# A change to a kernel

A Trainium2 kernel in raw Bass. Each change is traced through the code before it is run; then its result is given, and at the end why.

## The inputs

From the reference program:

~~~python
kernel_name = 'mk_decoder_postln_d1_seqx_r4_81aeb2'
~~~

The reference program's inputs, by name, type and shape:

~~~text
x: float32 [8, 112, 256]
ctx_1024: float32 [8, 375, 256]
mask_1x1xSxS2_ik0: int32 [1, 1, 112, 375]
L0_attn_w_qkv: float32 [256, 3072]
L0_attn_w_out: float32 [1024, 256]
L0_attn_b_out: float32 [256]
L0_xattn_Wq: float32 [256, 256]
L0_xattn_bq: float32 [256]
L0_xattn_Wk: float32 [256, 256]
L0_xattn_bk: float32 [256]
L0_xattn_Wv: float32 [256, 256]
L0_xattn_bv: float32 [256]
L0_xattn_Wo: float32 [256, 256]
L0_xattn_bo: float32 [256]
L0_ffn_up: float32 [8, 512, 256]
L0_ffn_gate: float32 [8, 512, 256]
L0_ffn_down: float32 [8, 256, 512]
L0_ffn_router: float32 [8, 256]
L0_ffn_w_up_s: float32 [512, 256]
L0_ffn_w_gate_s: float32 [512, 256]
L0_ffn_w_down_s: float32 [256, 512]
~~~

## The kernel

This version passes the check below. Parts that the changes do not touch are left out, as marked.

~~~python
from contextlib import ExitStack
import concourse.bass as bass
from concourse import mybir
dt = mybir.dt
F32, F32R, BF16, I32, U32 = dt.float32, dt.float32r, dt.bfloat16, dt.int32, dt.uint32
ALU = mybir.AluOpType
ACT = mybir.ActivationFunctionType
AX = mybir.AxisListType
B, S, C = 8, 112, 256
KC = C // 128
H = 16
D1 = 64
INNER = H * D1
G1 = 4
S2 = 375
KT = 3
SK = S2 // KT
D2 = C // H
VP = 32
E, HID = 8, 512
HT = HID // 128
T = B * S
TILE = 128
ROUTED_TILES = (T - E) // TILE + E
EPS = 1e-5
MASKED = 1e30
STRIPS = 4
GROUPS = H // STRIPS
SLOTS = B * GROUPS
RING = 2 * STRIPS
FEWEST_TILES = -(-T // TILE)
EXTRA_TILES = ROUTED_TILES - FEWEST_TILES
PAIRS = B // 2
NT = T // TILE
S_PAIR = 2 * S
WARM = 3
def build(nc, a, out):
    ctx = ExitStack()
    with ctx:
        def sb(name, shape, d=F32):
            return ctx.enter_context(nc.sbuf_tensor(name, shape, d))
        def sem(name):
            return ctx.enter_context(nc.semaphore(name))
        def sems(name, n):
            return [sem(f"{name}_{j}") for j in range(n)]
        bank = [ctx.enter_context(nc.psum_tensor(f"bank{j}", [128, 512], F32)) for j in range(8)]
        slots_x = nc.dram_tensor("slots_x", (ROUTED_TILES * TILE, C), F32, kind="Internal").ap()
        slots_s = nc.dram_tensor("slots_s", (ROUTED_TILES * TILE, C + 1), F32, kind="Internal").ap()
        ident = sb("ident", [128, 128])
        minus_half = sb("minus_half", [128, 1])
        xres = sb("xres", [128, NT, C])
        x2T = sb("x2T", [128, KC, T])
# ... lines 53 to 66 left out
        UG, DN = KC * 2 * HID, HT * C
        ARENA = E * (UG + DN)
        arena = sb("arena", [128, ARENA])
        top = [0]
        def carve(n):
            top[0] += n
            assert top[0] <= ARENA
            return arena[:, top[0] - n:top[0]]
# ... lines 75 to 84 left out
        nm1 = sb("nm1", [S, H])
        rs1 = sb("rs1", [S, H])
        rc1 = sb("rc1", [S, H])
        mid = sb("mid", [128, 1, 2 * KC * S2])
        ctxT = mid[:, 0, :].rearrange("p (b k n) -> p b k n", b=2, k=KC)
        kT2 = sb("kT2", [128, 2, KC, S2])
        qz = sb("qz", [128, 2, KC, 2, 2, S])
        v2_all = sb("v2", [128, 2 * KT * H * VP])
        v2 = v2_all[0:SK, :].rearrange("p (b k h d) -> p b k h d", b=2, k=KT, h=H)
        qscale = sb("qscale", [128, 2, S_PAIR])
        parity = sb("parity", [128, 2])
        x1T = sb("x1T", [128, KC, T])
        p2_all = sb("p2", [128, RING * S2])
        p2 = [p2_all[0:S, j * S2:(j + 1) * S2] for j in range(RING)]
        pT_all = sb("pT2", [128, RING * KT * S])
        pT2 = pT_all[:, :].rearrange("p (r t n) -> p r t n", r=RING, t=KT)
        nm2 = sb("nm2", [S, H])
        oT2 = sb("oT2", [128, 4, S])
        o2 = sb("o2", [S, C])
        rc2 = sb("rc2", [S, H])
        on2T = x1T
        mask_i = sb("mask_i", [S, S2], I32)
        mask0 = sb("mask0", [S, S2])
        allm = sb("allm", [S, 1])
        anym = sb("anym", [S, 1])
        anyw = oT2[0:S, :, :].rearrange("p k n -> p (k n)")[:, 0:128]
        bias = mask0
        p1 = [p2_all[0:S, j * G1 * S:(j + 1) * G1 * S].rearrange("p (k n) -> p k n", k=G1) for j in range(4)]
        pT1 = [pT_all[0:S, j * G1 * S:(j + 1) * G1 * S].rearrange("p (k n) -> p k n", k=G1) for j in range(4)]
        SH = 4 * TILE
        hTs = pT_all[:, 0:HT * SH].rearrange("p (k n) -> p k n", k=HT)
        gs = pT_all[:, HT * SH:(HT + 1) * SH]
        routerT = sb("routerT", [128, KC, E])
        upto = qscale[:, 0, 0:128]
        ones = sb("ones", [128, 128])
        used = qz[:, 0].rearrange("p m a j n -> p (m a j n)")
        logit, top8, onehot, incl, fills, pos = (
            used[:, j * NT * E:(j + 1) * NT * E].rearrange("p (b e) -> p b e", e=E) for j in range(6))
        fills = fills.rearrange("p b e -> p (b e)").rearrange("p (e b) -> p e b", e=E)
        cnt = used[:, 6 * NT * E:6 * NT * E + (NT + 1) * E].rearrange("p (b e) -> p b e", e=E)
        tidx = sb("tidx", [128, NT, 8], U32)
        ntile = used[:, 784:784 + E]
        ends = used[:, 800:800 + E + 1]
        slotf = used[:, 768:768 + NT]
        slot = sb("slot", [128, NT], U32)
        steps7 = sb("steps7", [128, 7])
        eidx = sb("eidx", [128, E])
        tiles_i = sb("tiles_i", [1, ROUTED_TILES])
        past = used[0:1, 512:512 + ROUTED_TILES * (E - 1)].rearrange("p (t e) -> p t e", e=E - 1)
        expertf = sb("expertf", [1, ROUTED_TILES])
        expert = sb("expert", [1, ROUTED_TILES], I32)
        taken = sb("taken", [1, EXTRA_TILES])
        extraf = sb("extraf", [1, 1])
        extra_i = sb("extra_i", [1, 1], I32)
        spent = kT2[:, :, :, :].rearrange("p b k n -> p (b k n)")
        xs = spent[:, 0:C]
        xsT = spent[:, C:2 * C].rearrange("p (k n) -> p k n", k=KC)
        lgT = mid[0:E, 0, 0:T]
        hr = mid[:, 0, 0:HID]
        hrT = spent[:, 2 * C:2 * C + HID].rearrange("p (k n) -> p k n", k=HT)
        gr = p2_all[:, 2 * C:2 * C + HID]
        zr = p2_all[:, 0:C]
        shared_r = p2_all[:, 4 * C:5 * C + 1]
        fin = [p2_all[:, j * C:(j + 1) * C] for j in (6, 7)]
        ysh = v2_all[:, 0:NT * (C + 1)].rearrange("p (b n) -> p b n", b=NT)
        mv3 = used[:, 640:642]
        st3 = used[:, 704:710]
        ve3 = used[:, 816:818]
        rs3 = used[:, 832:834]
        pause = sem("pause")
        consts = sem("consts")
        w_loaded = {n: sem(f"w_{n}") for n in ("out", "x", "small", "mask", "shared")}
        w_qk, w_v = sems("w_qk", 8), sems("w_v", 2)
# ... lines 158 to 183 left out
        y2, st2, ag2, ve2, rstd2, x2_done = (sem(n) for n in ("y2", "st2", "ag2", "ve2", "rstd2", "x2_done"))
        x2t_pe, x2t_sb = sem("x2t_pe"), sem("x2t_sb")
        lgt_sb = sem("lgt_sb")
        s_logit, s_route, s_incl, s_eload = sem("s_logit"), sem("s_route"), sem("s_incl"), sem("s_eload")
        sh_gu, sh_g, sh_h, sh_y, sh_ysb = (sem(n) for n in ("sh_gu", "sh_g", "sh_h", "sh_y", "sh_ysb"))
        scattered, tokens, shared_out = sem("scattered"), sem("tokens"), sem("shared_out")
# ... lines 190 to 195 left out
        PE_S2, PE_V2, PE_M2 = bank[0:STRIPS], bank[5], bank[6]
        PE_T2 = (bank[4], bank[7], PE_S2[0], PE_S2[1])
        PE_L2 = PE_S2[2]
        def head1(g, n):
            return 2 * G1 * (g // 2) + 2 * n + g % 2
        ROUTE_ONEHOT, ROUTE_SLOTS, ROUTE_EXPERTS = 4, 13 + NT, 19 + NT
        def routed_tiles(eng):
            eng.wait_ge(s_route, ROUTE_EXPERTS)
            return eng.value_load(extra_i[0:1, 0:1], min_val=0, max_val=EXTRA_TILES) + FEWEST_TILES
        def width(grp):
            return min(SH, T - grp * SH)
        block = ctx.enter_context(nc.Block())
        @block.sync
        def _(sp):
# ... lines 210 to 221 left out
            sp.dma_start(cols[:, 0, :], a["bq"]).then_inc(w_loaded["small"], 16)
            sp.dma_start(cols[:, 1, :], a["bk"]).then_inc(w_loaded["small"], 16)
            sp.dma_start(routerT[:], a["router"]).then_inc(w_loaded["small"], 16)
            for j, n in enumerate(("wq", "wk", "wv", "wo")):
                sp.dma_start(wx[:, j], a[n]).then_inc(w_loaded["small"], 16)
            for p in range(2):
                sp.dma_start(ctxT[:, p], a["ctxT"][p]).then_inc(ctx_loaded[p], 16)
            sp.dma_start(ugs[:], a["ug"][E]).then_inc(w_loaded["shared"], 16)
            sp.dma_start(dns[:], a["dn"][E]).then_inc(w_loaded["shared"], 16)
            sp.wait_ge(consts, 3)
            for t in range(ROUTED_TILES):
                sp.dma_start(slots_x[t * TILE:(t + 1) * TILE, :], blank[:, 0:C]).then_inc(zeroed, 16)
            for t in range(ROUTED_TILES):
                sp.dma_start(slots_s[t * TILE:(t + 1) * TILE, :], blank[:]).then_inc(zeroed, 16)
            def load_ctx(b):
                sp.wait_ge(v_pe, (b - 2) * KT + KT)
                sp.dma_start(ctxT[:, b % 2], a["ctxT"][b]).then_inc(ctx_loaded[b % 2], 16)
# ... lines 239 to 245 left out
            def load_tile(t):
                sp.dma_start(xs, slots_x[bass.ds(t * TILE, TILE), :]).then_inc(xs_loaded, 16)
            def load_shared(t):
                sp.dma_start(shared_r, slots_s[bass.ds(t * TILE, TILE), :]).then_inc(shared_in, 16)
            sp.wait_ge(scattered, 16 * NT)
            load_tile(0)
# ... lines 252 to 270 left out
        def _(g):
            g.memset(ident[:], 0.0).then_inc(consts, 1)
            g.memset(minus_half[:], -0.5).then_inc(consts, 1)
            g.memset(blank[:, 0:C], 0.0)
# ... lines 275 to 293 left out
            def root(p, done):
                g.tensor_tensor(rstd[:, p:p + 1], veps[:, p:p + 1], minus_half[:], ALU.pow).then_inc(done, 1)
# ... lines 296 to 304 left out
            def add_bo(t):
                g.wait_ge(x1_done, t + 1)
                if t < 2:
                    g.wait_ge(y1, NT)
                else:
                    g.wait_ge(y2, t - 1)
                g.tensor_tensor(xb[:, t % 2], xres[:, t], rows[:, 2], ALU.add).then_inc(xb2, 1)
# ... lines 312 to 321 left out
            g.wait_ge(s_route, ROUTE_SLOTS)
            g.wait_ge(zeroed, 16 * 2 * ROUTED_TILES)
            g.wait_ge(x2_done, NT)
            for b in range(NT):
                g.indirect_dma_start(slots_x, bass.IndirectOffsetOnAxis(slot[:, b:b + 1], 0), xres[:, b], None).then_inc(scattered, 16)
            g.wait_ge(pv2, SLOTS)
            g.iota(ysh[:, :, C:C + 1], pattern=[[TILE, NT]], base=0, channel_multiplier=1,
                   allow_small_or_imprecise_dtypes=True).then_inc(tokens, 1)
            g.wait_ge(tokens, 1)
            for b in range(NT):
# ... lines 332 to 335 left out
            def root3(t, p):
                g.wait_ge(ve3s, t + 1)
                g.tensor_tensor(rs3[:, p:p + 1], ve3[:, p:p + 1], minus_half[:], ALU.pow).then_inc(rstd3, 1)
            def to_out(t, p):
                g.wait_ge(done3, t + 1)
                g.sem_inc(pause, 1)
                g.indirect_dma_start(flat, bass.IndirectOffsetOnAxis(ids[:, p:p + 1], 0), fin[p], None,
                                     bounds_check=T - 1, oob_is_err=False).then_inc(stored, 16)
# ... lines 344 to 349 left out
        def _(pe):
            def project_qk(n):
# ... lines 352 to 363 left out
                J = PE_J1[n % 2]
# ... lines 365 to 400 left out
            def turn(g, b):
                if b == 0:
                    pe.wait_ge(consts, 4)
                pe.wait_ge(norm1, b * 4 + (g + 1))
                if b * 4 + g >= 1:
                    pe.wait_ge(pt1, b * 4 + g)
                for n in range(G1):
                    mm = pe.transpose(PE_T1[0:S, n * S:(n + 1) * S], p1[g][:, n, :], ident[0:S, 0:S])
                mm.then_inc(turn1, 1)
# ... lines 410 to 422 left out
            def out1(t):
                pe.wait_ge(ot1[1], t + 2)
                pe.wait_ge(ot1[0], t + 2)
                if t == 0:
                    pe.wait_ge(w_loaded["out"], 16)
                    pe.wait_ge(prep, 7)
                else:
                    pe.wait_ge(y1, t)
                for k in range(8):
                    mm = pe.matmul(PE_W1[:, 0:C], oT1[:, k, t * TILE:(t + 1) * TILE], wout[:, k, :], start=(k == 0), stop=(k == 7))
                mm.then_inc(wout1, 1)
            def turn_x1(t, M=PE_M2):
                pe.wait_ge(x1_done, t + 1)
                for k in range(KC):
                    mm = pe.transpose(M[:, k * TILE:(k + 1) * TILE], xres[:, t, k * 128:(k + 1) * 128], ident[:])
                mm.then_inc(x1t_pe, 1)
            def project_q(i, M=PE_M2):
                pe.wait_ge(x1t_sb, 5 if i == 1 else min(-(-(i + 1) * S_PAIR // TILE), NT))
                for m in range(KC):
                    for k in range(KC):
                        mm = pe.matmul(M[:, m * S_PAIR:(m + 1) * S_PAIR], wx[:, 0, k, m * 128:(m + 1) * 128],
                                       x1T[:, k, i * S_PAIR:(i + 1) * S_PAIR], start=(k == 0), stop=(k == KC - 1))
                mm.then_inc(q_pe, 1)
            def project_k(m, b, M=PE_M2):
                if m == 0:
                    pe.wait_ge(ctx_loaded[b % 2], (b // 2 + 1) * 16)
                for k in range(KC):
                    mm = pe.matmul(M[:, 0:S2], wx[:, 1, k, m * 128:(m + 1) * 128], ctxT[:, b % 2, k, :],
                                   start=(k == 0), stop=(k == KC - 1))
                mm.then_inc(k_pe, 1)
            def project_v(t, b, M=PE_M2):
                for k in range(KC):
                    mm = pe.matmul(M[0:SK, 0:C], ctxT[:, b % 2, k, t * SK:(t + 1) * SK], wx[:, 2, k, :],
                                   start=(k == 0), stop=(k == KC - 1))
                mm.then_inc(v_pe, 1)
            def between1(b, c):
                J = PE_J1[c % 2]
# ... lines 460 to 493 left out
            for b in range(B):
# ... lines 495 to 513 left out
                if b == 1:
                    pe.wait_ge(prep, 5)
                    pe.matmul(PE_W1[:, 0:S], anyw, ident[0:S, 0:S], start=True, stop=True).then_inc(q_any, 1)
            def score2(n):
                b, g = n // GROUPS, n % GROUPS
# ... lines 519 to 523 left out
                else:
                    pe.wait_ge(max2, n * STRIPS)
                if g == 0:
                    pe.wait_ge(q_sb, b // 2 + 1)
# ... lines 528 to 534 left out
            def turn2_(n, r):
                pe.wait_ge(exp2, n * STRIPS + r + 1)
                if n == 0 and r == 0:
                    pe.wait_ge(pt1, 4 * B)
                elif n == 0 and r == 1:
                    pe.wait_ge(y1, NT)
                elif r == 0:
                    pe.wait_ge(pt2_act, n * 3 - 2)
                elif r == 1:
                    pe.wait_ge(pt2_act, n * 3 - 1)
                elif n + 1 < SLOTS:
                    pe.wait_ge(max2, (n + 1) * STRIPS + r - 1)
                i = n * STRIPS + r
                for t in range(KT):
                    mm = pe.transpose(PE_T2[r][0:SK, t * S:(t + 1) * S], p2[i % RING][:, t * SK:(t + 1) * SK], ident[0:S, 0:S])
                mm.then_inc(turn2, 1)
            def value2(n):
                b, g = n // GROUPS, n % GROUPS
                pe.wait_ge(pt2_act, n * 3 + 3)
                pe.wait_ge(pt2_dve, n + 1)
                if g == 0:
                    pe.wait_ge(v_sb, b * KT + KT)
                    if b == 0:
                        pe.wait_ge(ot1[0], B)
                    else:
                        pe.wait_ge(ot2, b)
                for t in range(KT):
                    for r in range(STRIPS):
                        mm = pe.matmul(PE_V2[VP * r:VP * r + VP, g * S:(g + 1) * S], v2[:, b % 2, t, g * STRIPS + r, :],
                                       pT2[0:SK, (n * STRIPS + r) % RING, t, :], start=(t == 0), stop=(t == KT - 1))
                mm.then_inc(pv2, 1)
            def turn_o(b, M=PE_M2):
                pe.wait_ge(ot2, b + 1)
                for n in range(4):
                    mm = pe.transpose(M[0:S, n * 128:(n + 1) * 128], oT2[:, n, :], ident[:])
                mm.then_inc(on_pe, 1)
            def turn_on(b, M=PE_M2):
                pe.wait_ge(on_sb, b + 1)
                for k in range(KC):
                    mm = pe.transpose(M[:, k * S:(k + 1) * S], o2[:, k * 128:(k + 1) * 128], ident[0:S, 0:S])
                mm.then_inc(ont_pe, 1)
            def out2(t):
                pe.wait_ge(ont_sb, t + 2)
                for k in range(KC):
                    mm = pe.matmul(PE_M2[:, 0:C], on2T[:, k, t * TILE:(t + 1) * TILE], wx[:, 3, k, :], start=(k == 0), stop=(k == KC - 1))
                mm.then_inc(wo_pe, 1)
            def turn_x2(t, M=PE_L2):
                pe.wait_ge(x2_done, t + 1)
                for k in range(KC):
                    mm = pe.transpose(M[:, k * TILE:(k + 1) * TILE], xres[:, t, k * 128:(k + 1) * 128], ident[:])
                mm.then_inc(x2t_pe, 1)
# ... lines 586 to 604 left out
            def between(n, place):
                b, g = n // GROUPS, n % GROUPS
                if place == 1:
                    pe.wait_ge(max2, n * STRIPS + 3)
                if b == 0:
                    between_first(g, place)
# ... lines 611 to 644 left out
            def lent_banks_back(n):
# ... lines 646 to 651 left out
                if g == 2 and b >= 3:
                    pe.wait_ge(x2t_sb, b - 2)
                if g == 3 and b + 1 < B:
                    pe.wait_ge(v_sb, (b + 1) * KT + 1)
# ... lines 656 to 661 left out
                    turn2_(n - 1, 1)
                between(n, 0)
                if n >= 1:
                    turn2_(n - 1, 2)
                    turn2_(n - 1, 3)
                between(n, 1)
                between(n, 2)
                if n >= 2:
                    value2(n - 2)
            turn2_(SLOTS - 1, 0)
            turn2_(SLOTS - 1, 1)
            turn_x2(NT - 2)
            turn2_(SLOTS - 1, 2)
            turn2_(SLOTS - 1, 3)
            value2(SLOTS - 2)
            def logits_t(t, n, bk):
                pe.wait_ge(x2t_sb, t + n)
                for k in range(KC):
                    mm = pe.matmul(bk[0:E, 0:n * TILE], routerT[:, k, :], x2T[:, k, t * TILE:(t + n) * TILE],
                                   start=(k == 0), stop=(k == KC - 1))
                mm.then_inc(s_logit, 1)
            def shared(n, part):
                if part == 0 and n >= 2:
                    pe.wait_ge(sh_h, n - 1)
                grp, m = n // HT, n % HT
                for k in range(KC):
                    mm = pe.matmul(bank[2 + 2 * (n % 2) + part][:, 0:width(grp)], ugs[:, k, part * HID + m * 128:part * HID + (m + 1) * 128],
                                   x2T[:, k, grp * SH:grp * SH + width(grp)], start=(k == 0), stop=(k == KC - 1))
                mm.then_inc(sh_gu, 1)
            def shared_down(grp):
                pe.wait_ge(sh_h, (grp + 1) * HT)
                for n in range(width(grp) // TILE):
                    t = grp * 4 + n
                    if t >= 2:
                        pe.wait_ge(sh_ysb, t - 1)
                    for m in range(HT):
                        mm = pe.matmul(bank[6 + t % 2][:, 0:C], hTs[:, m, n * TILE:(n + 1) * TILE], dns[:, m, :],
                                       start=(m == 0), stop=(m == HT - 1))
                    mm.then_inc(sh_y, 1)
            pe.wait_ge(w_loaded["shared"], 32)
            value2(SLOTS - 1)
            logits_t(0, 4, bank[0])
            pe.wait_ge(y2, NT - 1)
            turn_o(B - 1)
            logits_t(4, 2, bank[1])
            turn_on(B - 1)
            shared(0, 0)
            out2(NT - 1)
            shared(0, 1)
            shared(1, 0)
            pe.wait_ge(y2, NT)
            turn_x2(NT - 1, PE_M2)
            shared(1, 1)
            logits_t(NT - 1, 1, bank[7])
            for t in range(NT):
                if t in (0, NT - 1):
                    pe.wait_ge(lgt_sb, 2 if t == 0 else 3)
                mm = pe.transpose(bank[6][:, t * E:(t + 1) * E], lgT[:, t * TILE:(t + 1) * TILE], ident[0:E, 0:E])
            mm.then_inc(s_logit, 1)
            shared(2, 0)
            shared(2, 1)
            pe.wait_ge(s_route, ROUTE_ONEHOT)
            pe.matmul(bank[1][:, 0:NT * E], upto, onehot.rearrange("p b e -> p (b e)"), start=True, stop=True)
            pe.matmul(bank[1][:, NT * E:2 * NT * E], ones[:], onehot.rearrange("p b e -> p (b e)"),
                      start=True, stop=True).then_inc(s_incl, 1)
            for n in (3, 4):
                shared(n, 0)
                shared(n, 1)
            shared_down(0)
            for n in (5, 6):
                shared(n, 0)
                shared(n, 1)
            tiles = routed_tiles(pe)
            XB, GB, UB, HB, YB = bank[0], bank[2], bank[4], bank[1], bank[6]
            def head_tile(t, first):
                pe.wait_ge(xs_loaded, t * 16 + 16)
                if not first:
                    pe.wait_ge(xst_sb, t)
                for k in range(KC):
                    mm = pe.transpose(XB[:, k * 128:(k + 1) * 128], xs[:, k * 128:(k + 1) * 128], ident[:])
                mm.then_inc(xst_pe, 1)
            def gate(t, e, first):
                pe.wait_ge(xst_sb, t + 1)
                if not first:
                    pe.wait_ge(g_sb, t)
                for k in range(KC):
                    mm = pe.matmul(GB[:, :], xsT[:, k, :], arena[:, bass.ds(e[k], HID)], start=(k == 0), stop=(k == KC - 1))
                mm.then_inc(gu_pe, 1)
            def up(t, e):
                for k in range(KC):
                    mm = pe.matmul(UB[:, :], xsT[:, k, :], arena[:, bass.ds(e[KC + k], HID)], start=(k == 0), stop=(k == KC - 1))
                mm.then_inc(gu_pe, 1)
            def turn_h(t, first):
                pe.wait_ge(h_sb, t + 1)
                if not first:
                    pe.wait_ge(ht_sb, t)
                for m in range(HT):
                    mm = pe.transpose(HB[:, m * 128:(m + 1) * 128], hr[:, m * 128:(m + 1) * 128], ident[:])
                mm.then_inc(ht_pe, 1)
            def down(t, e, first):
                pe.wait_ge(ht_sb, t + 1)
                if first:
                    pe.wait_ge(sh_ysb, NT)
                else:
                    pe.wait_ge(sum3, t)
                for m in range(HT):
                    mm = pe.matmul(YB[:, 0:C], hrT[:, m, :], arena[:, bass.ds(e[m], C)], start=(m == 0), stop=(m == HT - 1))
                mm.then_inc(yr_pe, 1)
            def of_expert(t, offsets):
                e = pe.value_load(expert[0:1, bass.ds(t, 1)], min_val=0, max_val=E - 1)
                return [pe.snap(e * (UG + DN) + o) for o in offsets]
            def gates_ups(t):
                return of_expert(t, [part * HID + k * 2 * HID for part in range(2) for k in range(KC)])
            def downs(t):
                return of_expert(t, [UG + m * C for m in range(HT)])
# ... lines 777 to 786 left out
            def step(t, first, last):
                e = gates_ups(t + 1)
                gate(t + 1, e, False)
                d = downs(t)
                turn_h(t, first)
                up(t + 1, e)
                if not last:
                    head_tile(t + 2, False)
                down(t, d, first)
# ... lines 796 to 803 left out
        def _(act):
            def evac_v(c, b):
                act.wait_ge(v1_pe, 2 * b + c + 1)
                if b >= 2:
                    act.wait_ge(pv1[1], b - 1)
                act.activation(v1[b % 2][:, 512 * c:512 * (c + 1)], PE_J1[c][0:S, :], ACT.Copy).then_inc(v1_sb, 1)
            def exps(g, b):
                act.wait_ge(max1, b * 4 + (g + 1))
                if b >= 1:
                    act.wait_ge(turn1, b * 4 + (g - 3))
                for n in range(G1):
                    h = G1 * g + n
                    e = act.activation(p1[g][:, n, :], PE_S1[g % 2][0:S, n * S:(n + 1) * S], ACT.Exp,
                                       bias=nm1[:, h:h + 1], accum_out=rs1[:, h:h + 1])
                e.then_inc(exp1[g], 1)
            def evac_o(half, b):
                act.wait_ge(pv1[half], b + 1)
                act.activation(oT1[:, 4 * half:4 * half + 4, b * S:(b + 1) * S],
                               PE_U1[half][:, 0:4 * S].rearrange("p (k n) -> p k n", k=4), ACT.Copy).then_inc(ot1[half], 1)
            def evac_k(m, b, J=PE_M2):
                act.wait_ge(k_pe, b * KC + (m + 1))
                act.activation(kT2[:, b % 2, m, :], J[:, 0:S2], ACT.Identity, bias=cols[:, 1, m:m + 1]).then_inc(k_sb, 1)
            def evac_x1(t, M=PE_M2):
                act.wait_ge(x1t_pe, t + 1)
                act.activation(x1T[:, :, t * TILE:(t + 1) * TILE], M[:, 0:KC * TILE].rearrange("p (k n) -> p k n", k=KC),
                               ACT.Copy).then_inc(x1t_sb, 1)
            def evac_on(b):
                act.wait_ge(ont_pe, b + 1)
                act.activation(on2T[:, :, b * S:(b + 1) * S], PE_M2[:, 0:KC * S].rearrange("p (k n) -> p k n", k=KC),
                               ACT.Copy).then_inc(ont_sb, 1)
            def evac_x2(t, M=PE_L2):
                act.wait_ge(x2t_pe, t + 1)
                act.activation(x2T[:, :, t * TILE:(t + 1) * TILE], M[:, 0:KC * TILE].rearrange("p (k n) -> p k n", k=KC),
                               ACT.Copy).then_inc(x2t_sb, 1)
            act.dma_start(xT[:, 0], a["xT"][:, 0]).then_inc(xT_loaded[0], 16)
            for c in range(2):
# ... lines 840 to 861 left out
            def exps2(n, r):
                i = n * STRIPS + r
                act.wait_ge(max2, i + 1)
                act.activation(p2[i % RING], p2[i % RING], ACT.Exp, bias=nm2[:, i % H:i % H + 1], scale=-1.0).then_inc(exp2, 1)
            def evac_pt(n, r):
                i = n * STRIPS + r
                act.wait_ge(turn2, i + 1)
                if n >= 2:
                    act.wait_ge(pv2, n - 1)
                act.activation(pT2[0:SK, i % RING], PE_T2[r][0:SK, 0:KT * S].rearrange("p (k n) -> p k n", k=KT),
                               ACT.Copy).then_inc(pt2_act, 1)
            def before_exps(n):
                b, g = n // GROUPS, n % GROUPS
                if b == 0 and g >= 2:
                    evac_x1(g + 2)
                if g == 1 and 1 <= b < B - 1:
                    evac_k(0, b + 1)
# ... lines 879 to 895 left out
                    evac_pt(n - 1, 0)
                exps2(n, 0)
                if n >= 1:
                    evac_pt(n - 1, 1)
                exps2(n, 1)
                between(n, 0)
                if n >= 1:
                    evac_pt(n - 1, 2)
                exps2(n, 2)
                between(n, 1)
                exps2(n, 3)
            evac_pt(SLOTS - 1, 0)
            evac_pt(SLOTS - 1, 1)
            evac_x2(NT - 2)
            evac_pt(SLOTS - 1, 2)
            def evac_logits(n, t0, t1, bk):
                act.wait_ge(s_logit, n)
                act.activation(lgT[:, t0 * TILE:t1 * TILE], bk[0:E, 0:(t1 - t0) * TILE], ACT.Copy).then_inc(lgt_sb, 1)
            def shared_silu(n):
                act.wait_ge(sh_gu, 2 * n + 1)
                if n >= 1:
                    act.wait_ge(sh_h, n)
                act.activation(gs[:, 0:width(n // HT)], bank[2 + 2 * (n % 2)][:, 0:width(n // HT)], ACT.Silu).then_inc(sh_g, 1)
            evac_logits(1, 0, 4, bank[0])
            evac_on(B - 1)
            evac_logits(2, 4, NT - 1, bank[1])
            shared_silu(0)
            evac_x2(NT - 1, PE_M2)
            for n in range(1, 2 * HT):
                shared_silu(n)
            def tile_silu(t, first):
                act.wait_ge(gu_pe, t * 2 + 1)
                if not first:
                    act.wait_ge(h_sb, t)
                act.activation(gr[:], bank[2][:], ACT.Silu).then_inc(g_sb, 1)
            def evac_h(t, first):
                act.wait_ge(ht_pe, t + 1)
                if not first:
                    act.wait_ge(yr_pe, t)
                act.activation(hrT, bank[1][:].rearrange("p (k n) -> p k n", k=HT), ACT.Copy).then_inc(ht_sb, 1)
            tiles = routed_tiles(act)
            tile_silu(0, True)
            tile_silu(1, False)
# ... lines 939 to 944 left out
        def _(v):
            def evac_qk(n):
                i, u = n // 8, n % 8
                v.wait_ge(qk_pe, n + 1)
                if i >= 2:
                    v.wait_ge(scores1[3], 2 * i - 2)
                dst = (qT if u < 4 else kT)[i % 2][:, 2 * (u % 4):2 * (u % 4) + 2, :]
                v.tensor_scalar(dst, PE_J1[n % 2][:, 0:2 * S_PAIR].rearrange("p (k n) -> p k n", k=2),
                                D1 ** -0.5 if u < 4 else 1.0, None, ALU.mult).then_inc(qk_sb, 1)
            def rowmax(g, b):
                v.wait_ge(scores1[g], b + 1)
                if b >= 1:
                    v.wait_ge(exp1[g], b)
                v.tensor_reduce(nm1[:, G1 * g:G1 * g + G1], PE_S1[g % 2][0:S, 0:G1 * S].rearrange("p (k n) -> p k n", k=G1),
                                AX.X, ALU.max, negate=True).then_inc(max1, 1)
            def normalise(g, b):
                c = slice(G1 * g, G1 * g + G1)
                v.wait_ge(exp1[g], b + 1)
                v.reciprocal(rc1[:, c], rs1[:, c]).then_inc(rcp1, 1)
                v.wait_ge(rcp1, b * 4 + (g + 1))
                v.tensor_tensor(p1[g], p1[g], rc1[:, c].unsqueeze(2).to_broadcast([S, G1, S]), ALU.mult).then_inc(norm1, 1)
            def evac_pt(g, b):
                v.wait_ge(turn1, b * 4 + (g + 1))
                if b >= 1:
                    v.wait_ge(pv1[g // 2], b)
                v.tensor_copy(pT1[g], PE_T1[0:S, 0:G1 * S].rearrange("p (k n) -> p k n", k=G1)).then_inc(pt1, 1)
            def layernorm_a(src, done, added, b, p, sy, ss, sa, sv):
                v.wait_ge(done, b + 1)
                v.wait_ge(added, b + 1)
                v.tensor_tensor(ybuf[:, p], src, xb[:, p], ALU.add).then_inc(sy, 1)
                v.wait_ge(sy, b + 1)
                v.bn_stats(stats[:, p], ybuf[:, p]).then_inc(ss, 1)
                v.wait_ge(ss, b + 1)
                v.sem_inc(pause, 1)
                v.bn_aggr(mv[:, p], stats[:, p]).then_inc(sa, 1)
                v.wait_ge(sa, b + 1)
                v.tensor_scalar(veps[:, p:p + 1], mv[:, p, 1:2], EPS, None, ALU.add).then_inc(sv, 1)
            def ln1_a(t):
                layernorm_a(PE_W1[:, 0:C], wout1, xb1, t, t % 2, y1, st1, ag1, ve1)
            def ln1_b(t):
                p = t % 2
                v.wait_ge(rstd1, t + 1)
                v.tensor_scalar(xres[:, t], ybuf[:, p], mv[:, p, 0:1], rstd[:, p:p + 1], ALU.subtract, ALU.mult).then_inc(x1_done, 1)
            def mask_bias():
                v.wait_ge(w_loaded["mask"], 16)
                v.tensor_scalar(mask0[:], mask_i[:], 0.0, None, ALU.is_equal).then_inc(prep, 1)
                v.wait_ge(prep, 1)
                v.tensor_reduce(allm[:], mask0[:], AX.X, ALU.min).then_inc(prep, 1)
                v.wait_ge(prep, 2)
                v.tensor_scalar(anym[:], allm[:], -1.0, 1.0, ALU.mult, ALU.add).then_inc(prep, 1)
                v.wait_ge(prep, 3)
                v.wait_ge(consts, 5)
                v.tensor_scalar(anyw, ones[0:S, :], anym[:], None, ALU.mult).then_inc(prep, 1)
                v.tensor_scalar(bias[:], mask0[:], anym[:], MASKED, ALU.mult, ALU.mult).then_inc(prep, 1)
            def query_scale():
                v.wait_ge(q_any, 1)
                v.wait_ge(consts, 4)
                v.tensor_reduce(parity[:], ident[:].rearrange("p (a two d) -> p two a d", two=2, d=D2), AX.XY, ALU.add).then_inc(prep, 1)
                v.wait_ge(prep, 6)
                for par in range(2):
                    last = v.tensor_scalar(qscale[:, par].rearrange("p (j n) -> p j n", j=2),
                                           PE_W1[:, 0:S].unsqueeze(1).to_broadcast([128, 2, S]),
                                           parity[:, par:par + 1], -D2 ** -0.5, ALU.mult, ALU.mult)
                last.then_inc(prep, 1)
            def evac_q(i, M=PE_M2):
                v.wait_ge(q_pe, i + 1)
                if i == 0:
                    v.wait_ge(prep, 7)
                if i >= 2:
                    v.wait_ge(scores2, (2 * i - 2) * GROUPS)
                for m in range(KC):
                    last = v.scalar_tensor_tensor(out=qz[:, i % 2, m].rearrange("p a j n -> p a (j n)"),
                                                  in0=M[:, m * S_PAIR:(m + 1) * S_PAIR].unsqueeze(1).to_broadcast([128, 2, S_PAIR]),
                                                  scalar=cols[:, 0, m:m + 1], in1=qscale[:], op0=ALU.add, op1=ALU.mult)
                last.then_inc(q_sb, 1)
            def evac_v(t, b, M=PE_M2):
                v.wait_ge(v_pe, b * KT + (t + 1))
                v.tensor_tensor(v2[:, b % 2, t, :, 0:D2], M[0:SK, 0:C].rearrange("p (h d) -> p h d", h=H),
                                rows[0:SK, 1, :].rearrange("p (h d) -> p h d", h=H), ALU.add).then_inc(v_sb, 1)
# ... lines 1024 to 1066 left out
            def mask_and_max(n, r):
                i = n * STRIPS + r
                v.wait_ge(scores2, n + 1)
                if i >= RING:
                    v.wait_ge(turn2, i - RING + 1)
                v.sem_inc(pause, 1)
                v.tensor_tensor_reduce(p2[i % RING], PE_S2[r][0:S, 0:S2], bias[:], 1.0, 3e38, ALU.add, ALU.min,
                                       accum_out=nm2[:, i % H:i % H + 1]).then_inc(max2, 1)
            def evac_pt2(n):
                i = n * STRIPS + STRIPS - 1
                v.wait_ge(turn2, i + 1)
                if n >= 2:
                    v.wait_ge(pv2, n - 1)
                v.tensor_copy(pT2[0:SK, i % RING], PE_T2[STRIPS - 1][0:SK, 0:KT * S].rearrange("p (k n) -> p k n", k=KT)).then_inc(pt2_dve, 1)
            def evac_ot(b):
                v.wait_ge(pv2, GROUPS * (b + 1))
                if b >= 1:
                    v.wait_ge(on_pe, b)
                v.tensor_copy(oT2[:], PE_V2[:, 0:4 * S].rearrange("p (k n) -> p k n", k=4)).then_inc(ot2, 1)
            def normalise2(b, M=PE_M2):
                o = M[0:S, :].rearrange("p (h d) -> p h d", h=H)
                v.wait_ge(on_pe, b + 1)
                v.reciprocal(rc2[:].unsqueeze(2), o[:, :, D2:D2 + 1]).then_inc(rc_done, 1)
                v.wait_ge(rc_done, b + 1)
                v.tensor_tensor(o2[:].rearrange("p (h d) -> p h d", h=H), o[:, :, 0:D2],
                                rc2[:].unsqueeze(2).to_broadcast([S, H, D2]), ALU.mult).then_inc(on_sb, 1)
            def ln2_a(t):
                layernorm_a(PE_M2[:, 0:C], wo_pe, xb2, t, t % 2, y2, st2, ag2, ve2)
            def ln2_b(t):
                p = t % 2
                v.wait_ge(rstd2, t + 1)
                v.tensor_scalar(xres[:, t], ybuf[:, p], mv[:, p, 0:1], rstd[:, p:p + 1], ALU.subtract, ALU.mult).then_inc(x2_done, 1)
# ... lines 1099 to 1135 left out
            ln2_b(NT - 2)
            evac_pt2(SLOTS - 1)
            evac_ot(B - 1)
            normalise2(B - 1)
            ln2_a(NT - 1)
            ln2_b(NT - 1)
            def shared_product(k):
                v.wait_ge(sh_g, k + 1)
                v.wait_ge(sh_gu, 2 * k + 2)
                v.tensor_tensor(hTs[:, k % HT, 0:width(k // HT)], gs[:, 0:width(k // HT)], bank[3 + 2 * (k % 2)][:, 0:width(k // HT)], ALU.mult).then_inc(sh_h, 1)
            n = [0]
            def chain(ins):
                n[0] += 1
                ins.then_inc(s_route, 1)
                v.wait_ge(s_route, n[0])
            v.wait_ge(s_logit, 3)
            v.tensor_copy(lgT[:, (NT - 1) * TILE:T], bank[7][0:E, 0:TILE]).then_inc(lgt_sb, 1)
            shared_product(0)
            v.wait_ge(s_logit, 4)
            chain(v.tensor_copy(logit, bank[6][:, 0:NT * E].rearrange("p (b e) -> p b e", b=NT)))
            for b in range(NT):
                m = v.max(top8[:, b], logit[:, b])
            chain(m)
            for b in range(NT):
                m = v.max_index(tidx[:, b], top8[:, b], logit[:, b])
            chain(m)
            v.wait_ge(consts, 9)
            chain(v.tensor_tensor(onehot, eidx[:].unsqueeze(1).to_broadcast([128, NT, E]),
                                  tidx[:, :, 0:1].to_broadcast([128, NT, E]), ALU.is_equal))
            assert n[0] == ROUTE_ONEHOT
            shared_product(1)
            v.wait_ge(s_incl, 1)
            chain(v.tensor_copy(incl, bank[1][:, 0:NT * E].rearrange("p (b e) -> p b e", b=NT)))
            v.memset(cnt[:, 0, :], 0.0)
            chain(v.memset(ends[:, 0:1], 0.0))
# ... lines 1171 to 1199 left out
            def shared_sum(b):
                v.wait_ge(sh_y, b + 1)
                v.tensor_tensor(ysh[:, b, 0:C], bank[6 + b % 2][:, 0:C], xres[:, b], ALU.add).then_inc(sh_ysb, 1)
            v.wait_ge(x2_done, NT)
            for b in range(4):
# ... lines 1205 to 1209 left out
            def evac_x(t, first):
                v.wait_ge(xst_pe, t + 1)
                if not first:
                    v.wait_ge(gu_pe, t * 2)
                v.tensor_copy(xsT, bank[0][:, 0:KC * 128].rearrange("p (k n) -> p k n", k=KC)).then_inc(xst_sb, 1)
            def product(t, first):
                v.wait_ge(g_sb, t + 1)
                v.wait_ge(gu_pe, t * 2 + 2)
                if not first:
                    v.wait_ge(ht_pe, t)
                v.tensor_tensor(hr[:], gr[:], bank[4][:], ALU.mult).then_inc(h_sb, 1)
            def finish(t, first, p=0):
                v.wait_ge(yr_pe, t + 1)
                v.wait_ge(shared_in, t * 16 + 16)
                if not first:
                    v.wait_ge(done3, t)
                v.tensor_tensor(zr, bank[6][:, 0:C], shared_r[:, 0:C], ALU.add).then_inc(sum3, 1)
                if not first and p == 0:
                    v.wait_ge(stored, t * 16)
# ... lines 1229 to 1255 left out
def kernel(**inputs):
# ... lines 1257 to 1260 left out
    def tiles(w):
        return np.ascontiguousarray(w.reshape(-1, 128, w.shape[1]).transpose(1, 0, 2))
    def split(w, n):
        return np.ascontiguousarray(w.reshape(KC, 128, n, -1).transpose(1, 2, 0, 3))
    def per_batch(x):
        return np.ascontiguousarray(x.transpose(0, 2, 1).reshape(B, KC, 128, -1).transpose(0, 2, 1, 3))
    def by_group(w, axis):
        split = w.shape[:axis] + (2, STRIPS, 2, D2) + w.shape[axis + 1:]
        return np.ascontiguousarray(np.swapaxes(w.reshape(split), axis + 1, axis + 2).reshape(w.shape))
    gates = list(g["L0_ffn_gate"]) + [g["L0_ffn_w_gate_s"]]
    ups = list(g["L0_ffn_up"]) + [g["L0_ffn_w_up_s"]]
    downs = list(g["L0_ffn_down"]) + [g["L0_ffn_w_down_s"]]
    arrays = {
        "xT": split(g["x"].reshape(T, C).T, PAIRS),
        "x": np.ascontiguousarray(g["x"].reshape(NT, TILE, C).transpose(1, 0, 2)),
        "ctxT": per_batch(g["ctx_1024"]),
        "mask": np.ascontiguousarray(g["mask_1x1xSxS2_ik0"].reshape(S, S2)),
        "wqk": split(g["L0_attn_w_qkv"][:, 0:2 * INNER], 16),
        "wv1": split(g["L0_attn_w_qkv"][:, 2 * INNER:], 2),
        "wout": tiles(g["L0_attn_w_out"]),
        "b_out": g["L0_attn_b_out"].reshape(1, C),
        "bv": by_group(g["L0_xattn_bv"], 0).reshape(1, C),
        "bo": g["L0_xattn_bo"].reshape(1, C),
        "bq": np.ascontiguousarray(g["L0_xattn_bq"].reshape(KC, 128).T),
        "bk": np.ascontiguousarray(g["L0_xattn_bk"].reshape(KC, 128).T),
        "router": tiles(g["L0_ffn_router"].T),
        "wq": tiles(g["L0_xattn_Wq"].T),
        "wk": tiles(g["L0_xattn_Wk"].T),
        "wv": tiles(by_group(g["L0_xattn_Wv"].T, 1)),
        "wo": tiles(by_group(g["L0_xattn_Wo"].T, 0)),
        "ug": np.stack([tiles(np.concatenate([a, b]).T) for a, b in zip(gates, ups)]),
        "dn": np.stack([tiles(d.T) for d in downs]),
    }
    nc = bacc.Bacc("TRN2", target_bir_lowering=False, num_devices=1)
    aps = {n: nc.dram_tensor("in_" + n, v.shape, dt.from_np(v.dtype), kind="ExternalInput").ap() for n, v in arrays.items()}
    out = nc.dram_tensor("out_x", (B, S, C), F32, kind="ExternalOutput").ap()
    build(nc, aps, out)
    r = run_bass_kernel_spmd(nc, [{"in_" + n: v for n, v in arrays.items()}], core_ids=[0])
    return r.results[0]["out_x"]
~~~

## The check

Each version is built for the chip and then run in the instruction-level simulator with its race detector on. The run must end, and the outputs must be finite and agree with the reference within bounds. A version can fail by a data race, a semaphore race, a deadlock, NaN or inf, wrong values, a read of memory that it has not written, or a refusal by the build. The simulator fills memory that was never written with NaN and refuses most reads of bytes that still belong to an earlier tile.

## Change 1, to the kernel above

~~~diff
--- before.py
+++ after.py
@@ -98,10 +98,10 @@
         p2 = [p2_all[0:S, j * S2:(j + 1) * S2] for j in range(RING)]
         pT_all = sb("pT2", [128, RING * KT * S])
         pT2 = pT_all[:, :].rearrange("p (r t n) -> p r t n", r=RING, t=KT)
-        nm2 = sb("nm2", [S, H])
+        nm2 = nm1[0:S, :]
         oT2 = sb("oT2", [128, 4, S])
         o2 = sb("o2", [S, C])
-        rc2 = sb("rc2", [S, H])
+        rc2 = rc1[0:S, :]
         on2T = x1T
         mask_i = sb("mask_i", [S, S2], I32)
         mask0 = sb("mask0", [S, S2])
@@ -114,7 +114,7 @@
         SH = 4 * TILE
         hTs = pT_all[:, 0:HT * SH].rearrange("p (k n) -> p k n", k=HT)
         gs = pT_all[:, HT * SH:(HT + 1) * SH]
-        routerT = sb("routerT", [128, KC, E])
+        routerT = sb("routerT", [128, KC, 32])
         upto = qscale[:, 0, 0:128]
         ones = sb("ones", [128, 128])
         used = qz[:, 0].rearrange("p m a j n -> p (m a j n)")
@@ -131,15 +131,15 @@
         eidx = sb("eidx", [128, E])
         tiles_i = sb("tiles_i", [1, ROUTED_TILES])
         past = used[0:1, 512:512 + ROUTED_TILES * (E - 1)].rearrange("p (t e) -> p t e", e=E - 1)
-        expertf = sb("expertf", [1, ROUTED_TILES])
+        expertf = used[0:1, 850:850 + ROUTED_TILES]
         expert = sb("expert", [1, ROUTED_TILES], I32)
-        taken = sb("taken", [1, EXTRA_TILES])
-        extraf = sb("extraf", [1, 1])
+        taken = used[0:1, 866:866 + EXTRA_TILES]
+        extraf = used[0:1, 874:875]
         extra_i = sb("extra_i", [1, 1], I32)
         spent = kT2[:, :, :, :].rearrange("p b k n -> p (b k n)")
         xs = spent[:, 0:C]
         xsT = spent[:, C:2 * C].rearrange("p (k n) -> p k n", k=KC)
-        lgT = mid[0:E, 0, 0:T]
+        lgT = mid[:, 0, 0:2 * TILE]
         hr = mid[:, 0, 0:HID]
         hrT = spent[:, 2 * C:2 * C + HID].rearrange("p (k n) -> p k n", k=HT)
         gr = p2_all[:, 2 * C:2 * C + HID]
@@ -674,20 +674,37 @@
             turn2_(SLOTS - 1, 2)
             turn2_(SLOTS - 1, 3)
             value2(SLOTS - 2)
-            def logits_t(t, n, bk):
-                pe.wait_ge(x2t_sb, t + n)
+            def logits_first():
+                pe.wait_ge(x2t_sb, NT - 1)
                 for k in range(KC):
-                    mm = pe.matmul(bk[0:E, 0:n * TILE], routerT[:, k, :], x2T[:, k, t * TILE:(t + n) * TILE],
+                    for j in range(STRIPS):
+                        n = len(range(j, NT - 1, STRIPS))
+                        tokens = x2T[:, k, :].rearrange("p (t n) -> p t n", n=TILE)[:, j:NT - 1:STRIPS, :]
+                        mm = pe.matmul(bank[0][32 * j:32 * j + 32, 0:n * TILE].rearrange("p (t n) -> p t n", n=TILE), routerT[:, k, :], tokens,
+                                       start=(k == 0), stop=(k == KC - 1))
+                mm.then_inc(s_logit, 1)
+            def logits_rest():
+                pe.wait_ge(x2t_sb, NT)
+                j = (NT - 1) % STRIPS
+                for k in range(KC):
+                    mm = pe.matmul(bank[7][32 * j:32 * j + 32, 0:TILE], routerT[:, k, :], x2T[:, k, (NT - 1) * TILE:T],
                                    start=(k == 0), stop=(k == KC - 1))
                 mm.then_inc(s_logit, 1)
-            def shared(n, part):
-                if part == 0 and n >= 2:
+            def turn_logits(half):
+                pe.wait_ge(lgt_sb, half + 1)
+                n = 32 * min(STRIPS, NT - half * STRIPS)
+                mm = pe.transpose(bank[6][:, half * 128:half * 128 + n], lgT[0:n, half * TILE:(half + 1) * TILE], ident[0:n, 0:n])
+                if half:
+                    mm.then_inc(s_logit, 1)
+            def shared(n, part, ks=range(KC)):
+                if part == 0 and n >= 2 and ks[0] == 0:
                     pe.wait_ge(sh_h, n - 1)
                 grp, m = n // HT, n % HT
-                for k in range(KC):
+                for k in ks:
                     mm = pe.matmul(bank[2 + 2 * (n % 2) + part][:, 0:width(grp)], ugs[:, k, part * HID + m * 128:part * HID + (m + 1) * 128],
                                    x2T[:, k, grp * SH:grp * SH + width(grp)], start=(k == 0), stop=(k == KC - 1))
-                mm.then_inc(sh_gu, 1)
+                if k == KC - 1:
+                    mm.then_inc(sh_gu, 1)
             def shared_down(grp):
                 pe.wait_ge(sh_h, (grp + 1) * HT)
                 for n in range(width(grp) // TILE):
@@ -700,30 +717,29 @@
                     mm.then_inc(sh_y, 1)
             pe.wait_ge(w_loaded["shared"], 32)
             value2(SLOTS - 1)
-            logits_t(0, 4, bank[0])
+            logits_first()
             pe.wait_ge(y2, NT - 1)
             turn_o(B - 1)
-            logits_t(4, 2, bank[1])
+            shared(0, 0, range(0, 1))
             turn_on(B - 1)
-            shared(0, 0)
+            shared(0, 0, range(1, 2))
             out2(NT - 1)
             shared(0, 1)
             shared(1, 0)
             pe.wait_ge(y2, NT)
-            turn_x2(NT - 1, PE_M2)
-            shared(1, 1)
-            logits_t(NT - 1, 1, bank[7])
-            for t in range(NT):
-                if t in (0, NT - 1):
-                    pe.wait_ge(lgt_sb, 2 if t == 0 else 3)
-                mm = pe.transpose(bank[6][:, t * E:(t + 1) * E], lgT[:, t * TILE:(t + 1) * TILE], ident[0:E, 0:E])
-            mm.then_inc(s_logit, 1)
+            turn_logits(0)
+            turn_x2(NT - 1, bank[1])
+            shared(1, 1, range(0, 1))
+            logits_rest()
+            shared(1, 1, range(1, 2))
+            turn_logits(1)
             shared(2, 0)
-            shared(2, 1)
+            shared(2, 1, range(0, 1))
             pe.wait_ge(s_route, ROUTE_ONEHOT)
             pe.matmul(bank[1][:, 0:NT * E], upto, onehot.rearrange("p b e -> p (b e)"), start=True, stop=True)
             pe.matmul(bank[1][:, NT * E:2 * NT * E], ones[:], onehot.rearrange("p b e -> p (b e)"),
                       start=True, stop=True).then_inc(s_incl, 1)
+            shared(2, 1, range(1, 2))
             for n in (3, 4):
                 shared(n, 0)
                 shared(n, 1)
@@ -908,19 +924,20 @@
             evac_pt(SLOTS - 1, 1)
             evac_x2(NT - 2)
             evac_pt(SLOTS - 1, 2)
-            def evac_logits(n, t0, t1, bk):
-                act.wait_ge(s_logit, n)
-                act.activation(lgT[:, t0 * TILE:t1 * TILE], bk[0:E, 0:(t1 - t0) * TILE], ACT.Copy).then_inc(lgt_sb, 1)
+            def evac_logits():
+                act.wait_ge(s_logit, 1)
+                act.activation(lgT[:, 0:TILE], bank[0][:, 0:TILE], ACT.Copy)
+                n = 32 * ((NT - 1) % STRIPS)
+                act.activation(lgT[0:n, TILE:2 * TILE], bank[0][0:n, TILE:2 * TILE], ACT.Copy).then_inc(lgt_sb, 1)
             def shared_silu(n):
                 act.wait_ge(sh_gu, 2 * n + 1)
                 if n >= 1:
                     act.wait_ge(sh_h, n)
                 act.activation(gs[:, 0:width(n // HT)], bank[2 + 2 * (n % 2)][:, 0:width(n // HT)], ACT.Silu).then_inc(sh_g, 1)
-            evac_logits(1, 0, 4, bank[0])
+            evac_logits()
             evac_on(B - 1)
-            evac_logits(2, 4, NT - 1, bank[1])
             shared_silu(0)
-            evac_x2(NT - 1, PE_M2)
+            evac_x2(NT - 1, bank[1])
             for n in range(1, 2 * HT):
                 shared_silu(n)
             def tile_silu(t, first):
@@ -1148,11 +1165,12 @@
                 n[0] += 1
                 ins.then_inc(s_route, 1)
                 v.wait_ge(s_route, n[0])
+            shared_product(0)
+            v.wait_ge(s_logit, 2)
+            rest = slice(32 * ((NT - 1) % STRIPS), 32 * ((NT - 1) % STRIPS) + 32)
+            v.tensor_copy(lgT[rest, TILE:2 * TILE], bank[7][rest, 0:TILE]).then_inc(lgt_sb, 1)
             v.wait_ge(s_logit, 3)
-            v.tensor_copy(lgT[:, (NT - 1) * TILE:T], bank[7][0:E, 0:TILE]).then_inc(lgt_sb, 1)
-            shared_product(0)
-            v.wait_ge(s_logit, 4)
-            chain(v.tensor_copy(logit, bank[6][:, 0:NT * E].rearrange("p (b e) -> p b e", b=NT)))
+            chain(v.tensor_copy(logit, bank[6][:, 0:NT * 32].rearrange("p (b e) -> p b e", b=NT)[:, :, 0:E]))
             for b in range(NT):
                 m = v.max(top8[:, b], logit[:, b])
             chain(m)
@@ -1283,7 +1301,7 @@
         "bo": g["L0_xattn_bo"].reshape(1, C),
         "bq": np.ascontiguousarray(g["L0_xattn_bq"].reshape(KC, 128).T),
         "bk": np.ascontiguousarray(g["L0_xattn_bk"].reshape(KC, 128).T),
-        "router": tiles(g["L0_ffn_router"].T),
+        "router": tiles(np.pad(g["L0_ffn_router"], ((0, 32 - E), (0, 0))).T),
         "wq": tiles(g["L0_xattn_Wq"].T),
         "wk": tiles(g["L0_xattn_Wk"].T),
         "wv": tiles(by_group(g["L0_xattn_Wv"].T, 1)),
~~~

### Trace

1. The diff, hunk by hunk.
 - `nm2` becomes a view of `nm1`, and `rc2` a view of `rc1`.
 - `routerT` widens from 8 to 32 columns per k; the host pads `router` to 32 rows.
 - `expertf`, `taken` and `extraf` become views of `used` at 850, 866 and 874.
 - `lgT` becomes 128 partitions by 256 columns of `mid`.
 - On PE, `logits_first` (bank 0, four strips), `logits_rest` (bank 7) and `turn_logits` (bank 6) replace `logits_t` and the seven transposes. `shared` gains `ks`. The tail is reordered, and `turn_x2(NT - 1)` moves to bank 1.
 - On ACT, one `evac_logits` of two copies replaces two calls, and `evac_x2(NT - 1)` reads bank 1.
 - On DVE, `shared_product(0)` moves first, the copy goes to a strip of `lgT`, the `s_logit` waits become 2 and 3, and `logit` reads stride 32.

2. `nm2` over `nm1`. Could `mask_and_max` overwrite a bias that `exps(g, 7)` still reads? The same instruction writes `p2[i]`, which already shares `p2_all` with `p1`. `p1[g]` covers 448g to 448g+448; `p2[0]` is 0..375, inside `p1[0]`, and `p2[3]` is 1125..1500, reaching `p1[3]`. A safe `p2[0]` write must follow the use of `p1[0]`, so it follows `exps(0, 7)`, which reads `nm1` columns 0..3. Items 0..3 write just those columns. Item 4, which touches column 4, follows item 3 on DVE, whose output needs `p1[3]` finished, after every `exps`. The untouched p2/p1 ordering covers the new alias.

3. `rc2` over `rc1`. Both are DVE work. `normalise2(0)` waits `on_pe`, which descends from `ot2`, `pv2`, `pt2_act` and `turn2_`; the first `turn2_` waits `pt1` at 4*B = 32, after all of `norm1`. No `rc1` read is outstanding.

4. Views in `used`. It has KC*2*2*S = 896 columns. ROUTED_TILES = 888//128 + 8 = 14 and EXTRA_TILES = 7, giving 850..864, 866..873 and 874..875. Neighbours: `cnt` 336..400, `past` 512..610, `mv3` 640, `st3` 704, `slotf` 768..775, `ntile` 784..792, `ends` 800..809, `ve3` 816..818, `rs3` 832..834. None overlap. The lines filling the three are left out, but they belong to the route chain that already writes `used`. `qz[:, 0]` last serves pair 2, long before. Space falls: routerT adds 2*24*4 = 192 bytes per partition, while removals give 64+64+56+28+4 = 216.

5. Router load. `np.pad` makes (32, 256); transposed and tiled it is (128, 2, 32), equal to `routerT[:]`. Rows 8..31 of each logit strip are zeros, not unwritten.

6. `logits_first`. NT-1 = 6, so j = 0 takes tiles 0,4; j = 1 takes 1,5; j = 2 takes 2; j = 3 takes 3. The widths are 256, 256, 128, 128, matching the moving operand. Outputs start at partitions 0, 32, 64, 96, and M = 32. With k outside j, four groups are open in bank 0 at once. Does a strip's `start` clear another strip's bits? The Trainium skill's PSUM page says the zero region is the bank by the quadrants written, and groups in different quadrants are independent; each strip is one quadrant. The local name `tokens` shadows the semaphore only inside that function.

7. Is bank 0 free? It held `turn2_(31, 2)`; `value2(31)` waits `pt2_act` 96, which includes that evacuation. `x2t_sb` 6 comes from `evac_x2(5)`, issued by ACT before `evac_pt(31, 2)`, so the stricter wait closes no cycle. `mid` held ctxT; its PE reads precede `s_logit` 1 in PE order, so `lgT` may be written.

8. `evac_logits`. The first copy reads `bank[0][:, 0:128]`, written by all four strips. The second has n = 32*(6%4) = 64 and reads `bank[0][0:64, 128:256]`, written by j = 0,1. Only the second increments. The PSUM page gives ScalarE a strict FIFO queue, and an engine-attached increment fires on completion; is the first copy's completion covered? The ACT `exps` loop has the same shape with p1 read on the last increment, and a later copy follows the first in one pipe.

9. `logits_rest`: j = 6%4 = 2, bank 7 partitions 64..96, after `x2t_sb` 7. DVE copies exactly that strip to `lgT[64:96, 128:256]`. ACT wrote 0..64 there, so `turn_logits(1)` with n = 96 reads only written bytes. For half 0, n = 128. Bank 6 columns are 0..128 and 128..224; tile b's logits sit at 32b..32b+8, which the DVE view `[:, :, 0:E]` of 224 columns takes. Values agree with the old layout.

10. Semaphores. `s_logit`: 1, 2, 3, all from PE. `lgt_sb`: ACT gives one and DVE one. Could DVE satisfy `turn_logits(0)`'s wait for 1? DVE needs `s_logit` 2 from `logits_rest`, which PE issues after passing that wait. No.

11. Banks in the tail. Bank 6: `out2(6)` is read by `ln2_a(6)`, and PE waits `y2` 7 before `turn_logits(0)`. Its next writer after `turn_logits(1)` is `shared_down(0)`, behind `s_route` 4, after the logit copy. Bank 1: `turn2_(31, 3)` was drained under `pt2_dve` 32; `turn_x2(6)` is drained by `x2t_sb` 7 before the `upto` matmul. Bank 7: `evac_pt(31, 1)` is inside `pt2_act` 96, and the strip copy precedes `s_route` 4.

12. Split `shared`. (0,0) now opens bank 2 before `turn_on`: `evac_x2(5)` already drained it under `x2t_sb` 6. (1,1) uses bank 5, drained by `ot2` 8 in `turn_o`. (2,1) opens bank 3 after `shared(2, 0)` waited `sh_h` 1, the product that read bank 3. No other matmul enters those banks between halves, and increments still occur once per `(n, part)`. Groups n < 4 read x2T 0..512; later ones follow `x2t_sb` 7.

13. Deadlock. DVE's `shared_product(0)` needs `sh_gu` 2 and `sh_g` 1; PE issues both parts before its `y2` 7 wait, and DVE's `ln2_a(6)` precedes the product. ACT runs silu 0, then `evac_x2(6)`, which needs `turn_x2(6)`; that needs `x2_done` 7, also earlier on DVE. `shared(2, 0)` needs only product 0. `s_route` 4 needs no part of `shared(2, 1)`. No cycle.

14. Reuse of `mid` by `hr`: `product(0)` waits `gu_pe` 2, after `turn_logits(1)` in PE order. Nothing found stands as a fault. The riskiest access is the interleaved four-strip accumulation in bank 0, closed by one quadrant per strip; next is `lgT[0:96]`, closed by the ACT and DVE copies under `lgt_sb` 2. The forecast is a pass, with hidden route lines the small remaining doubt.

Verdict before the run: it passes the check (chance of passing: 88 in 100).

### Result

The version passed the check. It also gave the right result on a Trainium2 chip.

## Why change 1 passed

A near version failed with a data race:

~~~text
PsumBankConflict: PSUM bank conflict (core 0): PE WRITE(bank2) and the earlier Activation READ(bank2) both use PSUM bank 2, partitions 0-31, and nothing orders them: the earlier instruction is Activation instruction #425 and engine PE is only synchronized with Activation instructions through #424.
Prior Instruction I-4282 : ACT Activation wait:S[sh_gu]>=1 out=[dt.float32@pT2_set+2048:[[2688, 128], [1, 512]]] in=[dt.float32@bank2_set:[[512, 128], [1, 512]], 0, 1, 0] func=ActivationFunctionType.Silu  update:S[sh_g]++1
[cut]
~~~

From that version to this one:

~~~diff
--- before.py
+++ after.py
@@ -729,5 +729,5 @@
             pe.wait_ge(y2, NT)
             turn_logits(0)
-            turn_x2(NT - 1, PE_L2)
+            turn_x2(NT - 1, bank[1])
             shared(1, 1, range(0, 1))
             logits_rest()
@@ -938,5 +938,5 @@
             evac_on(B - 1)
             shared_silu(0)
-            evac_x2(NT - 1, PE_L2)
+            evac_x2(NT - 1, bank[1])
             for n in range(1, 2 * HT):
                 shared_silu(n)
~~~

The place that could break is the bank for the last transpose of x2. PE issues `shared(0, 0)` into bank 2, and ACT's `shared_silu(0)` reads that bank after `sh_gu` 1. PE's later waits before the transpose reach no further on ACT than `evac_on(B - 1)`: `ont_sb` in `out2(NT - 1)` is that copy's own increment, `lgt_sb` 1 is the earlier `evac_logits`, and `y2` and `x2_done` at NT = 7 come from DVE's `ln2_a` and `ln2_b`, which follow `out2(NT - 1)`; ACT issues the silu after that `evac_on`, so nothing has told PE that the silu finished. The near version transposed into `PE_L2`, which is `PE_S2[2]`, bank 2. The message names that pair: PE WRITE(bank2) against the ACT Silu read waiting on `sh_gu`, instruction #425, with PE synchronized only through #424.

`turn_x2(NT - 1, bank[1])` moves the write off that bank. Bank 1's last use was `turn2_(SLOTS - 1, 3)`; DVE's `evac_pt2` drained it, and `value2(SLOTS - 1)` waits `pt2_dve` 32 first. ACT reads bank 1 in `evac_x2(NT - 1, bank[1])`, and `logits_rest` waits `x2t_sb` 7 before PE writes bank 1 again.

The deciding rule is in the message and in the Trainium skill's PSUM page: two engines on one bank and quadrant must be ordered, whatever columns they touch. The page says such a collision raises an error on the chip; the near version on a chip: not run.

The trace in hindsight. The forecast was right. Step 11 decided it: bank 1 "was drained under `pt2_dve` 32; `turn_x2(6)` is drained by `x2t_sb` 7". It did not compare bank 2, whose silu read is the hazard the near run shows, and step 14 ranked bank 0's four strips as riskiest instead. Step 4 rested on left-out lines for the writers of `expertf`, `taken` and `extraf`. Step 8 argued by likeness with `exps` that the second copy's increment covers the first. The simulator pass shows no race reported there, and the chip run gave the right result.

To carry over. When a transpose or matmul is moved to another PSUM bank, find that bank's latest reader on ACT or DVE and the wait that tells PE it finished; a wait on an earlier instruction of that engine does not cover a later one.
